# A change to a kernel

A Trainium2 kernel in raw Bass. Each change is traced through the code before it is run; then its result is given, and at the end why.

## The inputs

The reference program's inputs, by name, type and shape:

~~~text
L0_attn_hidden_states: float32 [8, 512, 128]
L0_attn_Wq: float32 [128, 128]
L0_attn_Wk: float32 [128, 128]
L0_attn_Wv: float32 [128, 128]
L0_attn_Wlr: float32 [32, 128]
L0_attn_Wg: float32 [128, 128]
L0_attn_Wo: float32 [128, 128]
L0_attn_cq: float32 [128, 4]
L0_attn_ck: float32 [128, 4]
L0_attn_cv: float32 [128, 4]
L0_attn_W_in_init: float32 [1, 4, 16, 8]
L0_attn_W_out_init: float32 [1, 4, 16, 8]
L0_attn_ln_g: float32 [8]
L0_attn_ln_b: float32 [8]
L0_ffn_W_router: float32 [8, 128]
L0_ffn_W_gate: float32 [8, 512, 128]
L0_ffn_W_up: float32 [8, 512, 128]
L0_ffn_W_down: float32 [8, 128, 512]
L1_attn_in_proj_w: float32 [128, 512]
L1_attn_conv_w: float32 [256, 1, 4]
L1_attn_conv_b: float32 [256]
L1_attn_x_proj_w: float32 [256, 96]
L1_attn_dt_proj_w: float32 [64, 256]
L1_attn_dt_proj_b: float32 [256]
L1_attn_A_log: float32 [256, 16]
L1_attn_D_param: float32 [256]
L1_attn_out_proj_w: float32 [256, 128]
L1_ffn_gate_w: float32 [128, 8]
L1_ffn_gate_b: float32 [8]
L1_ffn_w1: float32 [8, 128, 512]
L1_ffn_b1: float32 [8, 512]
L1_ffn_w2: float32 [8, 512, 128]
L1_ffn_b2: float32 [8, 128]
~~~

## The kernel

This version passes the check below. Parts that the changes do not touch are left out, as marked.

~~~python
from contextlib import ExitStack
import concourse.bass as bass
from concourse import mybir
F32 = mybir.dt.float32
BF16 = mybir.dt.bfloat16
I32 = mybir.dt.int32
U32 = mybir.dt.uint32
ALU = mybir.AluOpType
ACT = mybir.ActivationFunctionType
AX_X = mybir.AxisListType.X
P = 128
B, L, D = 8, 512, 128
T = B * L
NT = T // P
G4 = NT // 4
H, HD, DI, CH = 16, 8, 4, 16
NCH = L // CH
E = 8
# ... lines 19 to 22 left out
CAP = int(1.25 * T / E)
CT = CAP // P
DIN, NS, DTR = 256, 16, 64
XD = DTR + 2 * NS
GD = DIN // P
# ... lines 28 to 32 left out
PARTS = ((0, SPLIT), (SPLIT, L))
EPS = 1e-5
SKIP = 1 << 20
def bc(ap, axis, n):
    a = ap.unsqueeze(axis)
    shape = list(a.shape)
    shape[axis] = n
# ... lines 40 to 64 left out
    def wait(self, n=None):
# ... lines 66 to 68 left out
    def link(self, ins):
        self.mark(ins)
        self.wait()
# ... lines 72 to 78 left out
def build(nc, d):
    with ExitStack() as ctx:
# ... lines 81 to 91 left out
        slots_x1 = dram("slots_x1", [E * CAP, D])
        slots_y1 = dram("slots_y1", [E * CAP, D])
        bc_scr = dram("bc_scr", [2 * 2 * NS, L])
        ps = ctx.enter_context(nc.psum_tensor("ps", [P, 8, 512], F32))
# ... lines 96 to 102 left out
        xn = sb("xn", [P, NT, D])
# ... lines 104 to 107 left out
        wproj = sb("wproj", [P, 4 * P])
# ... lines 109 to 116 left out
        cv = sb("cv", [P, 4, L])
        gateT = sb("gateT", [P, T])
        K = sb("K", [P, HD, L])
        V = sb("V", [P, HD, L])
        Q = sb("Q", [P, HD, L])
        O = sb("O", [P, HD, L])
        nrm = sb("nrm", [P, 2, L])
        LR = sb("LR", [P, 2, L])
# ... lines 125 to 132 left out
        sl_put = sb("sl_put", [P, 2, NT], I32)
# ... lines 134 to 145 left out
        route = Dispatch(O[:]), Dispatch(Q[:])
# ... lines 147 to 152 left out
        r = Region(xn[:])
# ... lines 154 to 158 left out
        LZ = r.take(2, L)
# ... lines 160 to 168 left out
        oT = (wu_a[:, E * F - B * SPLIT:E * F].rearrange("p (b t) -> p b t", b=B),
              wd_a[:, E * F - B * (L - SPLIT):E * F].rearrange("p (b t) -> p b t", b=B))
        gate_bt = gateT[:].rearrange("p (b t) -> p b t", b=B)
        groups = [(k, half) for k in range(L // P) for half in range(2)]
# ... lines 173 to 183 left out
        X = sb("X", [P, 2 * DI * HD])
        r = Region(wproj[:])
        KK, VC = r.take(2 * CH, HD), r.take(CH, HD)
        WI, WO = sb("WI", [P, 2, DI * HD]), sb("WO", [P, 2, DI * HD])
        MK, MQ, ZK, ZQ = (sb(n, [P, CH]) for n in ("MK", "MQ", "ZK", "ZQ"))
        M2, M3, Z2, Z3 = (sb(n, [P, 2 * DI]) for n in ("M2", "M3", "Z2", "Z3"))
        GR = sb("GR", [P, 4, DI * HD])
        seg = sb("seg", [P, DI * HD, CH + 1])
        r = Region(wg_a[:])
        w_inp, w_x1, w_dt1, w_o1 = r.take(2 * DIN), r.take(GD, XD), r.take(DIN), r.take(GD, D)
        conv_b1, dt_b1, d_1 = r.take(GD), r.take(GD), r.take(GD)
        a_neg, w_rt1, b_rt1, b_e1, b_e2 = r.take(GD, NS), r.take(E), r.take(E), r.take(E, FC), r.take(E)
        w_e2_odd, xg1_odd = r.take(FC, D), r.take(CT, D)
        w_cv = r.take(CONV, DIN)
        cw_rows = wu_a[:, 0:CONV * DIN].rearrange("p (k d) -> p k d", k=CONV)
        r = Region(wu_a[:])
        w_e1_even, w_e1_odd, w_e2_even, hid1 = r.take(F), r.take(F), r.take(FC, D), r.take(FC, CAP)
        r = Region(wd_a[:])
        xg1_even, xgT1, yg1, dA_far = r.take(CT, D), r.take(CAP), r.take(CT, D), r.take(4, L)
        w_e1, w_e2, xg1 = (w_e1_even, w_e1_odd), (w_e2_even, w_e2_odd), (xg1_even, xg1_odd)
        even_odd = [Region(K[:]), Region(gateT[:])]
        h1, res1, del1, dh1 = ([r.take(GD, L) for r in even_odd] for _ in range(4))
        r = Region(V[:])
        xd1, dA_near, sp1 = r.take(L), r.take(4, L), r.take(GD, L)
        r = Region(Q[:])
        st_g1, yc_g0, yo_g1 = r.take(2, L), r.take(4, L), r.take(2, L)
        r = Region(nrm[:])
        ye_g1 = r.take(L)
        st_g0 = LR[:]
        d_diag = upper[:], GR[:].rearrange("p a b -> p (a b)")
        yo_g1 = yo_g1[:, 0, :], yo_g1[:, 1, :], flat(seg[:])[:, 0:L]
        b_rows = cv[:]
# ... lines 216 to 227 stand in the diff
        consts_ready = sem("consts_ready")
        pool_order = sem("pool_order")
        zeroed = sem("zeroed")
        dve_order = sem("dve_order")
        act_order = sem("act_order")
        ln_var = sem("ln_var")
        ln_std = sem("ln_std")
        xn_ready = sem("xn_ready")
        xnT_ps = sem("xnT_ps")
        xnT_copied = sem("xnT_copied")
        proj_ps = sem("proj_ps")
        gate_ps = sem("gate_ps")
        lr_ps = sem("lr_ps")
        tap_first = sem("tap_first")
        taps_ready = sem("taps_ready")
        conv_done = sem("conv_done")
        silu_done = sem("silu_done")
        gate_copied = sem("gate_copied")
        lr_copied = sem("lr_copied")
        stored = [sem(f"stored{i}") for i in range(4)]
        lr_stored = [sem(f"lr_stored{k}") for k in range(2)]
        heads_loaded = sem("heads_loaded")
        squared = sem("squared")
        norm2 = sem("norm2")
        norm_root = sem("norm_root")
        lr_in = sem("lr_in")
        lr_log = sem("lr_log")
        logits_ps = sem("logits_ps")
        logits_ready = sem("logits_ready")
        probs_ready = sem("probs_ready")
        mask_ready = sem("mask_ready")
        ranks_ps = sem("ranks_ps")
        slots_ready = sem("slots_ready")
# ... lines 261 to 307 left out
        scattered1 = sem("scattered1")
# ... lines 309 to 315 left out
        sp_ready = sem("sp_ready")
        delta_ready = sem("delta_ready")
        b_used = sem("b_used")
        dA_ready = sem("dA_ready")
        scanned = sem("scanned")
        yc_ready = sem("yc_ready")
        bc_stored = sem("bc_stored")
        b_loaded = [sem(f"b_loaded{k}") for k in range(2)]
        inject0 = sem("inject0")
        dh_made = sem("dh_made")
        c_loaded = [sem(f"c_loaded{k}") for k in range(2)]
        y_paired = sem("y_paired")
        diag_ready = sem("diag_ready")
        y0_used = sem("y0_used")
        y1_used = sem("y1_used")
        yt_ready = sem("yt_ready")
        s1_ps = sem("s1_ps")
        s1_copied = sem("s1_copied")
        e1_loaded = [sem(f"e1_loaded{k}") for k in range(2)]
        moe_ps = sem("moe_ps")
        moe_out = sem("moe_out")
        y1_stored = sem("y1_stored")
        y1_gathered = [sem(f"y1_gathered{g}") for g in range(G4)]
        y1_scaled = sem("y1_scaled")
        own_g0 = sem("own_g0")
        own_g1 = sem("own_g1")
        out_ready = sem("out_ready")
        sp_log = sem("sp_log")
        sp_abs = sem("sp_abs")
        sp_exp = sem("sp_exp")
        res_ready = sem("res_ready")
        dh_ready = sem("dh_ready")
# ... lines 348 to 353 stand in the diff
            if not (isinstance(v, int) and v <= 0):
                eng.wait_ge(s, v)
        LAST = B - 1
        LAST_ORDER = (0, 1, 4, 5, 6, 2, 3, 7)
        def own(c):
            return c in (0, LAST)
        def product(c, g, n):
            if n < 0:
                c, n = c - 1, n + NS
            if own(c):
                return (own_g0, own_g1)[g], (NS if c else 0) + n + 1
            return (yc_ready, yc_g1_ready)[g], (c - 1) * NS + n + 1
        UNITS = NS // 2 + 1
        def units(c):
            return NS if own(c) else UNITS
        def units_before(c):
            return NS + (c - 1) * UNITS if c else 0
        def unit_ready(c, u):
            if own(c):
                return product(c, 1, u)
            if u < UNITS - 2:
                return y_paired, (c - 1) * (UNITS - 2) + u + 1
            return product(c, 1, u + NS - UNITS)
# ... lines 377 to 384 stand in the diff
        def delta_bank(r, g):
            return 6 if r else 7 - g
        def pq_of(eng, c):
            return eng.tensor_tensor(PQ, bc(Q[:, :, bass.ds(c * CH, CH)], 2, DI),
                                     bc(WI[:, 1, :].rearrange("p (D e) -> p e D", D=DI), 3, CH), ALU.mult)
        def op_of(eng):
            return eng.tensor_tensor(OP, bc(EQ, 2, HD), CS.rearrange("p (D e) l -> p D e l", D=DI)[:, :, :, 1:CH + 1], ALU.mult)
        block = ctx.enter_context(nc.Block())
        @block.sync
        def _(sp):
            for g in range(4):
                sp.dma_start(x[:, 8 * g:8 * g + 8, :],
                             d["x"].rearrange("(i p) c -> p i c", p=P)[:, 8 * g:8 * g + 8, :]).then_inc(x_loaded, 16)
            for dst, src in ((wproj[:], "wproj"), (wlr[:], "wlr"), (wo[:], "wo"),
                             (taps[:].rearrange("p a b -> p (a b)"), "taps"), (ln_gb[:], "ln_gb"), (wrt[:], "wrt"),
                             (X[:], "state0")):
                sp.dma_start(dst, d[src]).then_inc(w_loaded, 16)
            for dst, src in ((wg_a, "wg_a"), (wu_a, "wu_a"), (wd_a, "wd_a")):
                sp.dma_start(dst[:], d[src]).then_inc(we_loaded, 16)
            def heads_load(b):
                for w, dst in ((1, K), (2, V), (0, Q)):
                    cu = 3 * b + w
                    sp.wait_ge(stored[cu % 4], 16 * (cu // 4 + 1))
                    sp.dma_start(dst[b * H:(b + 1) * H, :, :],
                                 qkv_scr[w].rearrange("(h e) (b t) -> b h e t", h=H, b=B)[b]).then_inc(heads_loaded, 16)
                sp.wait_ge(lr_stored[b % 2], 16 * (b // 2 + 1))
                sp.dma_start(LZ[b * H:(b + 1) * H, :, :],
                             lr_scr.rearrange("(h j) (b t) -> b h j t", h=H, b=B)[b]).then_inc(heads_loaded, 16)
            sp.wait_ge(xn_ready, NT)
            for cu in range(NCU):
                b, w = divmod(cu, 3)
                sp.wait_ge(silu_done, cu + 1)
                sp.dma_start(qkv_scr[w, :, b * L:(b + 1) * L], cv[:, cu % 4, :]).then_inc(stored[cu % 4], 16)
                if w == 0 and b >= 1:
                    sp.wait_ge(lr_copied, b)
                    sp.dma_start(lr_scr[:, (b - 1) * L:b * L], LR[0:2 * H, (b - 1) % 2, :]).then_inc(lr_stored[(b - 1) % 2], 16)
# ... lines 421 to 423 left out
            sp.dma_start(lr_scr[:, (B - 1) * L:B * L], LR[0:2 * H, (B - 1) % 2, :]).then_inc(lr_stored[(B - 1) % 2], 16)
# ... lines 425 to 432 left out
            with sp.Fori(1, ROUTED_STEPS - 1) as c:
                for k in range(TPS):
                    sp.wait_ge(xg_used, c * TPS + (k + 1))
                    sp.dma_start(xg[:, k, :], slots_x[bass.ds((c + 1) * (TPS * P) + k * P, P), :]).then_inc(xg_loaded[k], 16)
                    sp.wait_ge(y_copied, c * TPS + (k + 2 - TPS))
                    sp.dma_start(slots_y[bass.ds((c - 1) * (TPS * P) + k * P, P), :], yg[:, k, :]).then_inc(y_stored[k], 16)
# ... lines 439 to 448 left out
            def turn(n):
                lo, hi = PARTS[n]
                sp.wait_ge(o_ready, n + 1)
                sp.dma_start(o_scr[n].rearrange("p (e t) -> p e t", e=HD), O[:, :, lo:hi]).then_inc(o_stored, 16)
# ... lines 453 to 460 left out
            def expert_loads(e, k):
                sp.dma_start(w_e1[k], d["w_e1"][bass.ds(e * P, P), :]).then_inc(e1_loaded[k], 16)
                sp.dma_start(flat(w_e2[k]), d["w_e2"][:, bass.ds(e * FC * D, FC * D)]).then_inc(e1_loaded[k], 16)
                sp.dma_start(xg1[k], slots_x1[bass.ds(e * CAP, CAP), :].rearrange("(i p) c -> p i c", p=P)).then_inc(e1_loaded[k], 16)
            def expert_store(e):
                sp.wait_ge(moe_out, e * PIECES + PIECES)
                sp.dma_start(slots_y1[bass.ds(e * CAP, CAP), :].rearrange("(i p) c -> p i c", p=P), yg1).then_inc(y1_stored, 16)
            def bc_store(r):
                sp.wait_ge(xd_copied, r + 1)
                sp.dma_start(bc_scr[2 * NS * (r % 2):2 * NS * (r % 2 + 1), :], xd1[DTR:XD, :]).then_inc(bc_stored, 16)
            def b_load(c, q):
                if q == 0:
                    sp.wait_ge(bc_stored, 16 * (c + 1))
                since(sp, b_used, c * NS + 2 * q - 2)
                pair = bc_scr.rearrange("(q n) t -> q (n t)", n=2)
                at = NS * (c % 2) + q
                sp.dma_start(b_rows[:, 2 * (q % 2):2 * (q % 2) + 2, :].rearrange("p n t -> p (n t)"),
                             pair[at:at + 1, :].partition_broadcast(P).rearrange("p o t -> p (o t)")).then_inc(b_loaded[q % 2], 16)
            def c_load(c, q):
                if q == 0:
                    sp.wait_ge(bc_stored, 16 * (c + 1))
                if 4 * c + q >= 2:
                    sp.wait_ge(*product(c, 1, 4 * q - 5))
                four = bc_scr.rearrange("(q n) t -> q (n t)", n=4)
                at = NS // 2 * (c % 2) + NS // 4 + q
                sp.dma_start(c_rows(c)[:, 4 * (q % 2):4 * (q % 2) + 4, :].rearrange("p n t -> p (n t)"),
                             four[at:at + 1, :].partition_broadcast(P).rearrange("p o t -> p (o t)")).then_inc(c_loaded[q % 2], 16)
            def row(c):
                for n in range(NS):
                    if n % 2 == 0 and n < NS - 2:
                        b_load(c, n // 2 + 1)
                    if n == 1 and c:
# ... lines 493 to 507 stand in the diff
                    for q in (piece_units(c, n - 1) if n else piece_units(c - 1, NS - 1) if c else ()):
                        e, p = divmod(q, PIECES)
                        if p == PIECES - 1:
                            expert_store(e)
                            if e + 2 < E:
                                expert_loads(e + 2, e % 2)
            bc_store(0)
            b_load(0, 0)
            c_load(0, 0)
            c_load(0, 1)
            for c in range(B):
                row(c)
            for k, g in enumerate(LAST_ORDER):
                sp.wait_ge(out_ready, k + 1)
                sp.dma_start(d["out"].rearrange("(i p) c -> p i c", p=P)[:, 4 * g:4 * g + 4, :], x[:, 4 * g:4 * g + 4, :]).then_inc(out_stored, 16)
            sp.wait_ge(out_stored, 16 * G4)
        @block.gpsimd
        def _(pool):
            o = Order(pool, pool_order)
            o.mark(pool.memset(ident[:], 0.0))
            o.mark(pool.memset(ones[:], 1.0))
            o.mark(pool.memset(zero, 0.0))
            o.mark(pool.memset(first_of_e[:], 1.0))
            o.link(pool.memset(seg[:], 1.0))
            pool.affine_select(out=ident[:], in_=ident[:], compare_op=ALU.not_equal, fill=1.0, base=0,
                               pattern=[[-1, P]], channel_multiplier=1).then_inc(consts_ready, 1)
            pool.affine_select(out=upper[:], in_=ones[:], compare_op=ALU.is_ge, fill=0.0, base=0,
                               pattern=[[1, P]], channel_multiplier=-1).then_inc(consts_ready, 1)
            pool.iota(iota_e[:], [[1, E]], base=0, channel_multiplier=0,
                      allow_small_or_imprecise_dtypes=True).then_inc(consts_ready, 1)
            pool.iota(iota_t[:], [[1, TILES_A]], base=0, channel_multiplier=0,
                      allow_small_or_imprecise_dtypes=True).then_inc(consts_ready, 1)
# ... lines 540 to 544 left out
            for r in range(E * CAP // (4 * P)):
                pool.dma_start(slots_x1[r * 4 * P:(r + 1) * 4 * P, :].rearrange("(p i) c -> p (i c)", p=P),
                               zero).then_inc(zeroed, 16)
            pool.wait_ge(zeroed, ZEROED)
            pool.wait_ge(slots_ready, 1)
            pool.wait_ge(xn_ready, NT)
            def scatter(lo, hi):
                for i in range(lo, hi):
                    for j in range(2):
                        pool.indirect_dma_start(out=slots_x, out_offset=bass.IndirectOffsetOnAxis(ap=sl_put[:, j, i:i + 1], axis=0),
                                                in_=xn[:, i, :], in_offset=None).then_inc(scattered, 16)
            tiles_before = NT // 2 - 2
            scatter(0, tiles_before)
            for c in range(FIRST):
                pool.wait_ge(rec_k, c + 1)
                scatter(tiles_before + (NT - tiles_before) * c // FIRST, tiles_before + (NT - tiles_before) * (c + 1) // FIRST)
            def q_product(c):
                pool.wait_ge(p3_ready, c)
                pool.wait_ge(q_ps, c)
                pq_of(pool, c).then_inc(pq_ready, 1)
            def o_product(c):
                pool.wait_ge(qh_ready, c + 1)
                pool.wait_ge(o_ps, c + 1)
                op_of(pool).then_inc(op_ready, 1)
            q_product(FIRST)
            with pool.Fori(FIRST, AFTER - 1) as c:
                o_product(c)
                q_product(c + 1)
            o_product(AFTER - 1)
            q_product(AFTER)
            def gather(lo, hi):
                for i in range(lo, hi):
                    for j, dst in enumerate((xn[:], xnT[:].rearrange("p (i c) -> p i c", c=D))):
                        pool.indirect_dma_start(out=dst[:, i, :], out_offset=None, in_=slots_y,
                                                in_offset=bass.IndirectOffsetOnAxis(ap=sl_put[:, j, i:i + 1], axis=0)
                                                ).then_inc(y_gathered[i // 4], 16)
            for k in range(TPS):
                pool.wait_ge(y_stored[k], 16 * (ROUTED_STEPS + 1))
            beside = 5
            for c in range(AFTER, NCH - 1):
                gather(beside * (c - AFTER), beside * (c - AFTER) + 2)
                o_product(c)
                q_product(c + 1)
                gather(beside * (c - AFTER) + 2, beside * (c + 1 - AFTER))
# ... lines 589 to 607 stand in the diff
                        pool.wait_ge(c_loaded[n // 4 % 2], c * 32 + (n // 8 * 16 + 16))
                    cn = c_rows(c)[:, n % 8, :]
                    pool.wait_ge(scanned, c * (GD * NS) + (GD * n + 1))
                    pool.wait_ge(y0_used, c * NS + (n - 3))
                    pool.tensor_tensor(yc_g0[:, n % 4, :], st_g0[:, n % 2, :], cn, ALU.mult).then_inc(yc_ready, 1)
                    u = n // 2 if n < NS - 2 else n - NS + UNITS
                    whole = n % 2 or n >= NS - 2
                    y = yo_g1[(units_before(c) + u) % 3] if whole else ye_g1
                    pool.wait_ge(scanned, c * (GD * NS) + (GD * n + 2))
                    if whole:
                        pool.wait_ge(y1_used, units_before(c) + u - 2)
                    else:
                        since(pool, y_paired, (c - 1) * (UNITS - 2) + u)
                    pool.tensor_tensor(y, st_g1[:, n % 2, :], cn, ALU.mult).then_inc(yc_g1_ready, 1)
                    if n % 2 and n < NS - 2:
                        pool.wait_ge(*product(c, 1, n))
                        pool.tensor_tensor(y, y, ye_g1, ALU.add).then_inc(y_paired, 1)
                    if n in (10, 11):
# ... lines 626 to 635 stand in the diff
            pool.wait_ge(inp_ps, B * 2 * GD)
            pool.wait_ge(scanned, LAST * GD * NS)
            pool.wait_ge(y0_used, LAST * NS)
            pool.wait_ge(y1_used, units_before(LAST))
            for g in LAST_ORDER:
                if g == 2:
                    pool.wait_ge(s1_ps, LAST)
                for i in range(4 * g, 4 * g + 4):
                    for j, dst in enumerate((y1_first, xnT[:].rearrange("p (i c) -> p i c", c=D))):
                        pool.indirect_dma_start(out=dst[:, i, :], out_offset=None, in_=slots_y1,
                                                in_offset=bass.IndirectOffsetOnAxis(ap=sl_get[:, j, i:i + 1], axis=0)
                                                ).then_inc(y1_gathered[g], 16)
        @block.tensor
        def _(pe):
            pe.wait_ge(consts_ready, 6)
            def logits(layer, tiles, w):
                for i in tiles:
                    m = pe.matmul(ps[:, logit_bank[layer], i * E:(i + 1) * E], xnT[:, i * P:(i + 1) * P], w, start=True, stop=True)
                return m
            def ranks(layer):
                pe.wait_ge(mask_ready, layer + 1)
                mk = route[layer].mask.rearrange("p i e -> p (i e)")
                pe.matmul(ps[:, rank_bank[layer], 0:NT * E], upper[:], mk, start=True, stop=True).then_inc(ranks_ps, 1)
                pe.matmul(ps[:, logit_bank[layer], 0:NT * E], ones[:], mk, start=True, stop=True).then_inc(ranks_ps, 1)
            for g in range(G4):
                if g >= 2:
                    pe.wait_ge(xnT_copied, g - 1)
                for j in range(4):
                    i = 4 * g + j
                    pe.wait_ge(xn_ready, i + 1)
                    t = pe.transpose(ps[:, g % 2, j * P:(j + 1) * P], xn[:, i, :], ident[:])
                t.then_inc(xnT_ps, 1)
            pe.wait_ge(w_loaded, 16 * 7)
            for b in range(B):
                rhs = xnT[:, b * L:(b + 1) * L]
                pe.wait_ge(xnT_copied, b + 1)
                for w in range(3):
# ... lines 673 to 675 left out
                    pe.matmul(ps[:, 2 + cu % 4, :], wproj[:, w * P:(w + 1) * P], rhs, start=True, stop=True).then_inc(proj_ps, 1)
# ... lines 677 to 679 left out
                pe.matmul(ps[:, 6, :], wproj[:, 3 * P:4 * P], rhs, start=True, stop=True).then_inc(gate_ps, 1)
# ... lines 681 to 684 left out
            pe.wait_ge(slots_ready, 1)
# ... lines 686 to 690 left out
            def up(c, k):
                n0 = c * TPS - FIRST * TPS
                off = pe.value_load(texp_i[0:1, bass.ds(n0 + k, 1)], min_val=0, max_val=(E - 1) * F)
                pe.wait_ge(xgT_copied, n0 + (k + 1))
                pe.matmul(ps[:, 1 + 2 * k, :], xgT[:, k, :], wg_a[:, bass.ds(off, F)], start=True, stop=True).then_inc(gu_ps, 1)
                pe.matmul(ps[:, 2 + 2 * k, :], xgT[:, k, :], wu_a[:, bass.ds(off, F)], start=True, stop=True).then_inc(gu_ps, 1)
# ... lines 697 to 701 left out
            def down(c, k):
                n0 = c * TPS - FIRST * TPS
                off = pe.value_load(texp_i[0:1, bass.ds(n0 + k, 1)], min_val=0, max_val=(E - 1) * F)
                pe.wait_ge(hidT_copied, n0 + (k + 1))
                pe.wait_ge(y_copied, n0 + (k + 1))
                for f in range(FC):
                    m = pe.matmul(ps[:, 0, 0:D], hidT[:, k, f * P:(f + 1) * P],
                                  wd_a[:, bass.ds(off + f * D, D)], start=(f == 0), stop=(f == FC - 1))
# ... lines 710 to 755 left out
            def o_mean(n, bank):
                lo, hi = PARTS[n]
                pe.wait_ge(o_copied, hi // CH + 1)
                over_e(O[:, :, lo:hi], bank, hi - lo).then_inc(o_mean_ps, 1)
# ... lines 760 to 769 left out
            def turn(g):
                pe.wait_ge(xn_ready, NT + 4 * g + 4)
                pe.wait_ge(s_used, g + 1)
                for j, i in enumerate(group_tiles(g)):
                    t = pe.transpose(ps[:, group_bank[g], j * P:(j + 1) * P], xn[:, i, :], ident[:])
# ... lines 775 to 799 left out
            def piece(q):
# ... lines 801 to 809 left out
                elif p < 10:
                    f, half = divmod(p - 2, 2)
                    m = pe.matmul(bank[:, 0:CAP // 2], w_e1[k][:, f * P:(f + 1) * P],
                                  xgT1[:, half * (CAP // 2):(half + 1) * (CAP // 2)], start=True, stop=True)
                elif p < 12:
                    half = p - 10
                    for f in range(FC):
                        m = pe.matmul(bank[:, 0:CAP // 2], w_e2[k][:, f, :],
                                      hid1[:, f, half * (CAP // 2):(half + 1) * (CAP // 2)], start=(f == 0), stop=(f == FC - 1))
# ... lines 819 to 822 left out
            def inner(r, g):
                bank = ps[:, in_bank(r, g), :]
                if g < GD:
                    for sh in range(CONV):
                        m = pe.matmul(bank[:, sh:L], w_cv[:, CONV - 1 - sh, g * P:(g + 1) * P], xnT[:, r * L:(r + 1) * L - sh],
                                      start=(sh == 0), stop=(sh == CONV - 1))
                else:
                    m = pe.matmul(bank, w_inp[:, g * P:(g + 1) * P], xnT[:, r * L:(r + 1) * L], start=True, stop=True)
# ... lines 831 to 838 left out
            def sum_g0(c, n):
                if n == 0:
                    since(pe, s1_copied, c)
# ... lines 842 to 928 left out
        def _(act):
# ... lines 930 to 936 left out
            for g in range(G4):
                act.wait_ge(xnT_ps, g + 1)
                act.activation(xnT[:, g * 512:(g + 1) * 512], ps[:, g % 2, :], ACT.Copy).then_inc(xnT_copied, 1)
# ... lines 940 to 943 left out
            for cu in range(NCU):
# ... lines 945 to 948 left out
                act.activation(cv[:, cu % 4, :], ps[:, 2 + cu % 4, :], ACT.Copy, scale=taps[:, w, 3:4]).then_inc(tap_first, 1)
                if cu >= 1:
                    silu(cu - 1)
                if w == 2:
                    act.wait_ge(gate_ps, b + 1)
                    act.activation(gateT[:, b * L:(b + 1) * L], ps[:, 6, :], ACT.Copy).then_inc(gate_copied, 1)
# ... lines 955 to 957 left out
                    act.activation(LR[0:2 * H, b % 2, :], ps[0:2 * H, 7, :], ACT.Copy).then_inc(lr_copied, 1)
# ... lines 959 to 976 left out
            def xT(c, k):
                act.wait_ge(xg_used, c * TPS - (FIRST * TPS - k - 1))
                act.activation(xgT[:, k, :], ps[:, 0, 0:P], ACT.Copy).then_inc(xgT_copied, 1)
# ... lines 980 to 982 left out
            def hT(c, k):
                act.wait_ge(hidT_ps, c * TPS - (FIRST * TPS - k - 1))
                act.activation(hidT[:, k, :], ps[:, 1 + 2 * k, :], ACT.Copy).then_inc(hidT_copied, 1)
            def y(c, k):
                act.wait_ge(y_ps, c * TPS - (FIRST * TPS - k - 1))
                act.wait_ge(y_stored[k], c * 16 - (FIRST - 1) * 16)
                act.activation(yg[:, k, :], ps[:, 0, 0:D], ACT.Copy).then_inc(y_copied, 1)
            def o_copy(c):
                act.wait_ge(o_ps, c + 2)
                act.activation(O[:, :, bass.ds(c * CH, CH)], ps[:, 7, 0:HD * CH].rearrange("p (d l) -> p d l", d=HD), ACT.Copy).then_inc(o_copied, 1)
            def packed(a, c, n):
                return a[:, :, bass.ds(c * CH, n * CH)].rearrange("p e t -> p t e")
            def step(c, here, before=False, after=False, start=False, last=False, early=None, late=None):
# ... lines 996 to 1011 left out
                if not last:
                    act.activation(VC, packed(V, c, 1), ACT.Copy).then_inc(v_packed, 1)
                    act.activation(KK, packed(K, c, 2), ACT.Copy).then_inc(k_packed, 1)
# ... lines 1015 to 1023 left out
                if not last:
# ... lines 1025 to 1030 left out
                if not last:
                    act.activation(VV.rearrange("p j (e l) -> p e j l", e=HD),
                                   V[:, :, bass.ds(c * CH, 2 * CH)].rearrange("p e (j l) -> p e j l", j=2), ACT.Copy).then_inc(v_pair, 1)
# ... lines 1034 to 1049 left out
            def o_square(n):
                lo, hi = PARTS[n]
                act.wait_ge(o_centred, n + 1)
                act.activation(o_sq[:, :, 0:hi - lo], O[:, :, lo:hi], ACT.Square).then_inc(o_squared, 1)
# ... lines 1054 to 1066 left out
            def decay_rates():
                act.wait_ge(w1_loaded, 16 * N_W1)
                o.link(act.activation(a_neg, a_neg, ACT.Exp))
                o.link(act.activation(a_neg, a_neg, ACT.Copy, scale=-1.0))
# ... lines 1071 to 1074 left out
            step(NCH - 1, False, last=True)
            o_copy(NCH - 1)
            def mix_silus(gs):
                for g in gs:
                    act.wait_ge(mix_ready, g + 1)
                    v = xn[:, 4 * g:4 * g + 4, :]
# ... lines 1081 to 1085 left out
            def xnT_copy(g):
                k, half = groups[g]
                act.wait_ge(xnT_ps, G4 + g + 1)
                act.activation(xnT[:].rearrange("p (b k t) -> p k b t", b=B, k=4)[:, k, 4 * half:4 * half + 4, :],
                               ps[:, group_bank[g], :].rearrange("p (b t) -> p b t", b=4), ACT.Copy).then_inc(xnT_copied, 1)
# ... lines 1091 to 1115 left out
            def piece(q):
# ... lines 1117 to 1119 left out
                if p < 2:
                    w = min(4, CT - 4 * p) * P
                    i = act.activation(xgT1[:, 4 * p * P:4 * p * P + w], bank[:, 0:w], ACT.Copy)
                elif p < 10:
                    f, half = divmod(p - 2, 2)
                    i = act.activation(hid1[:, f, half * (CAP // 2):(half + 1) * (CAP // 2)], bank[:, 0:CAP // 2], ACT.Relu,
                                       bias=b_e1[:, e, f:f + 1])
                elif p < 12:
                    half = p - 10
                    i = act.activation(yT1[:, half * (CAP // 2):(half + 1) * (CAP // 2)], bank[:, 0:CAP // 2], ACT.Identity,
                                       bias=b_e2[:, e:e + 1])
                else:
# ... lines 1132 to 1134 left out
                    i = act.activation(yg1[:, 4 * (p - 12):4 * (p - 12) + w, :], bank[:, 0:w * D].rearrange("p (i c) -> p i c", c=D), ACT.Copy)
# ... lines 1136 to 1148 left out
            def xd_copy(r, s):
                act.wait_ge(xd_ps, r + 1)
                since(act, bc_stored, 16 * r)
                act.activation(xd1[0:XD, :], ps[0:XD, 6, :], ACT.Copy).then_inc(xd_copied, 1)
# ... lines 1153 to 1157 left out
                for g in range(GD):
                    act.wait_ge(sp_abs, r * GD + (g + 1))
                    act.activation(sp1[:, g, :], sp1[:, g, :], ACT.Exp, scale=-1.0).then_inc(sp_exp, 1)
            def softplus_log(r, s):
                for g in range(GD):
                    act.wait_ge(sp_exp, r * GD + (g + 1))
                    act.activation(sp1[:, g, :], sp1[:, g, :], ACT.Ln, bias=1.0).then_inc(sp_log, 1)
            def decays(c, s, n):
                if n == 0:
                    act.wait_ge(delta_ready, c * GD + GD)
                for g in range(GD):
                    k = GD * n + g
                    since(act, scanned, c * (GD * NS) + (k - 7))
                    act.activation(dA(k), del1[s][:, g, :], ACT.Exp, scale=a_neg[:, g, n:n + 1]).then_inc(dA_ready, 1)
            def row(c, s):
                t = 1 - s
                r, r2 = c + 1, c + 2
                for n in range(NS):
                    if n + 2 < NS:
                        decays(c, s, n + 2)
                    elif c < LAST:
                        decays(r, t, n + 2 - NS)
                    if n == 4 and c:
                        s1_copy(c - 1)
                    if r < B:
                        if n == 4:
                            silus(r, t)
                        if n == 6:
                            xd_copy(r, t)
                        if n == 8:
                            softplus_parts(r, t, 0)
                        if n == 9:
# ... lines 1190 to 1209 stand in the diff
            xd_copy(0, 0)
            for g in range(GD):
                softplus_parts(0, 0, g)
            softplus_exp(0, 0)
            softplus_log(0, 0)
            decays(0, 0, 0)
            for g in range(GD):
                dh_copy(0, 0, g)
            for g in range(GD):
                taps1(1, 1, g)
            decays(0, 0, 1)
            for c in range(B):
                row(c, c % 2)
            def scale(g):
                act.wait_ge(y1_gathered[g], 16 * 8)
                for j, dst in enumerate((y1_first, xnT[:].rearrange("p (i c) -> p i c", c=D))):
                    for i in range(4 * g, 4 * g + 4):
                        a = act.activation(dst[:, i, :], dst[:, i, :], ACT.Copy, scale=w12[:, j, i:i + 1])
                a.then_inc(y1_scaled, 1)
            for g in LAST_ORDER[:2]:
                scale(g)
            s1_copy(B - 1)
            for k, g in enumerate(LAST_ORDER):
                if k + 2 < G4:
                    scale(LAST_ORDER[k + 2])
                act.wait_ge(mix_ready, G4 + k + 1)
                v = flat(y1_first)[:, g * 512:(g + 1) * 512]
                act.activation(v, v, ACT.Silu).then_inc(mix_silu, 1)
        @block.vector
        def _(dve):
            o = Order(dve, dve_order)
            tt = dve.tensor_tensor
            def layernorm():
# ... lines 1243 to 1251 left out
                for i in range(NT):
                    dve.tensor_scalar(xn[:, i, :], x[:, i, :], mv[:, i, 0:1], rstd[:, i:i + 1], ALU.subtract, ALU.mult).then_inc(xn_ready, 1)
            def dispatch(layer):
# ... lines 1255 to 1302 left out
                else:
                    o.link(dve.tensor_scalar(keep, rank, float(CAP), None, ALU.is_le))
                    o.link(dve.tensor_scalar(tl[:, 2, :], iota_e[:], float(CAP), -1.0, ALU.mult, ALU.add))
# ... lines 1306 to 1310 left out
                if layer == 0:
                    dve.tensor_copy(sl_put[:], slot[:]).then_inc(slots_ready, 1)
# ... lines 1313 to 1322 left out
                dve.tensor_copy(sl_put[:], slot[:]).then_inc(slots_ready, 1)
# ... lines 1324 to 1327 left out
            for cu in range(NCU):
                w, s = cu % 3, cu % 4
                dve.wait_ge(tap_first, cu + 1)
                for sh in (1, 2, 3):
                    i = dve.scalar_tensor_tensor(cv[:, s, sh:L], ps[:, 2 + s, 0:L - sh], taps[:, w, 3 - sh:4 - sh],
                                                 cv[:, s, sh:L], ALU.mult, ALU.add)
# ... lines 1334 to 1358 left out
            def keys_of(c):
                return K[:, :, bass.ds(c * CH, CH)]
# ... lines 1361 to 1376 left out
            def step(c, routed, first=False, last=False, alone=False, early=None, late=None):
                ts = bass.ds(c * CH, CH)
                kc, vc = K[:, :, ts], V[:, :, ts]
                lr_of = lambda j, c: LR[:, j, bass.ds(c * CH, 1)]
# ... lines 1381 to 1441 left out
                if last:
# ... lines 1443 to 1502 left out
            def o_centre(n):
                lo, hi = PARTS[n]
                dve.wait_ge(o_mean_ps, n + 1)
                dve.scalar_tensor_tensor(O[:, :, lo:hi], bc(ps[:, (1, 0)[n], 0:hi - lo], 1, HD), -1.0 / HD, O[:, :, lo:hi],
# ... lines 1507 to 1511 left out
            def o_scale(n):
# ... lines 1513 to 1515 left out
                tt(O[:, :, lo:hi], O[:, :, lo:hi], bc(nrm[:, 0, lo:hi], 1, HD), ALU.mult).then_inc(o_ready, 1)
# ... lines 1517 to 1525 left out
            step(NCH - 1, False, last=True)
            o.wait()
            def combine(g):
                a, b2 = xn[:, 4 * g:4 * g + 4, :], xnT[:].rearrange("p (i c) -> p i c", c=D)[:, 4 * g:4 * g + 4, :]
# ... lines 1530 to 1533 left out
            def add_group(g):
                v, xs = by_group(xn[:], g), by_group(x[:], g)
# ... lines 1536 to 1549 left out
            def group_norm(g):
# ... lines 1551 to 1553 left out
                for i in group_tiles(g):
                    dve.tensor_scalar(xn[:, i, :], x[:, i, :], mv[:, i, 0:1], rstd[:, i:i + 1], ALU.subtract, ALU.mult).then_inc(xn_ready, 1)
# ... lines 1556 to 1596 left out
            def delta_sum(r, s, g):
                dve.wait_ge(sp_log, r * GD + (g + 1))
                tt(del1[s][:, g, :], del1[s][:, g, :], sp1[:, g, :], ALU.add).then_inc(delta_ready, 1)
            def delta_h(r, s, g):
                dve.wait_ge(delta_ready, r * GD + (g + 1))
                tt(dh1[s][:, g, :], del1[s][:, g, :], h1[s][:, g, :], ALU.mult).then_inc(dh_made, 1)
# ... lines 1603 to 1626 left out
                    since(dve, y0_used, c * NS + (n - 3))
                    tt(yc_g0[:, n % 4, :], st(n, 0), cn, ALU.mult).then_inc(own_g0, 1)
                    since(dve, y1_used, units_before(c) + n - 2)
                    tt(yo_g1[(units_before(c) + n) % 3], st(n, 1), cn, ALU.mult).then_inc(own_g1, 1)
                for n in range(NS):
                    inject(n, 0)
                    inject(n, 1)
                    if own(c) and n:
                        own_products(n - 1)
                    scan(n, 0)
                    scan(n, 1)
                    if n == 1 and c:
                        finish(c - 1, t)
                if own(c):
                    own_products(NS - 1)
            for g in range(GD):
                dve.tensor_scalar(d_diag[g], ident[:], d_1[:, g:g + 1], None, ALU.mult).then_inc(diag_ready, 1)
            for g in range(GD):
                delta_sum(0, 0, g)
            for g in range(GD):
                delta_h(0, 0, g)
            for c in range(B):
                row(c, c % 2)
            finish(B - 1, 1)
            dve.wait_ge(s1_copied, B)
            last = None
            for k, g in enumerate((*LAST_ORDER, None)):
                if g is not None:
                    y1, y2 = (flat(a)[:, g * 512:(g + 1) * 512] for a in (y1_first, xnT[:]))
                    dve.wait_ge(y1_scaled, k + 1)
                    tt(y1, y1, y2, ALU.add).then_inc(mix_ready, 1)
                if last is not None:
# ... lines 1659 to 1665 stand in the diff
    import numpy as np
    c = np.ascontiguousarray
    a = {k: np.asarray(v) for k, v in inputs.items()}
    r = {}
    r["x"] = c(a["L0_attn_hidden_states"].reshape(T, D))
    r["wproj"] = c(np.concatenate([a[f"L0_attn_W{n}"].T for n in "qkvg"], axis=1))
    r["wlr"] = c(a["L0_attn_Wlr"].T)
    r["wo"] = c(a["L0_attn_Wo"].T)
    r["taps"] = c(np.concatenate([a["L0_attn_cq"], a["L0_attn_ck"], a["L0_attn_cv"]], axis=1))
    r["ln_gb"] = c(np.stack([np.tile(a["L0_attn_ln_g"], H), np.tile(a["L0_attn_ln_b"], H)], axis=1))
    st = np.concatenate([a[n][0].transpose(1, 0, 2).reshape(H, DI * HD) for n in ("L0_attn_W_in_init", "L0_attn_W_out_init")], axis=1)
    r["state0"] = c(np.tile(st, (B, 1)))
    r["wrt"] = c(a["L0_ffn_W_router"].T)
    r["wg_a"] = c(a["L0_ffn_W_gate"].transpose(2, 0, 1).reshape(D, E * F))
    r["wu_a"] = c(a["L0_ffn_W_up"].transpose(2, 0, 1).reshape(D, E * F))
    r["wd_a"] = c(a["L0_ffn_W_down"].reshape(E, D, FC, P).transpose(3, 0, 2, 1).reshape(P, E * FC * D))
    r["w_in1"] = c(a["L1_attn_in_proj_w"])
    rows = lambda m: c(m.reshape(GD, P, -1).transpose(1, 0, 2).reshape(P, -1))
    for n, k in (("w_x1", "x_proj_w"), ("w_o1", "out_proj_w"), ("conv_b1", "conv_b"),
                 ("dt_b1", "dt_proj_b"), ("d_1", "D_param"), ("a_log", "A_log")):
        r[n] = rows(a["L1_attn_" + k])
    r["conv_rows"] = c(a["L1_attn_conv_w"].reshape(DIN, CONV).T.reshape(1, CONV * DIN))
    r["w_dt1"] = c(a["L1_attn_dt_proj_w"])
    r["w_rt1"] = c(a["L1_ffn_gate_w"])
    r["b_rt1"] = c(a["L1_ffn_gate_b"].reshape(1, E))
    r["b_e1"] = c(a["L1_ffn_b1"].reshape(E, FC, P).transpose(2, 0, 1).reshape(P, E * FC))
    r["b_e2"] = c(a["L1_ffn_b2"].T)
    r["w_e1"] = c(a["L1_ffn_w1"].reshape(E * D, F))
    r["w_e2"] = c(a["L1_ffn_w2"].reshape(E, FC, P, D).transpose(2, 0, 1, 3).reshape(P, E * FC * D))
    return r
def kernel(**inputs):
    import numpy as _np
# ... lines 1698 to 1707 left out
    return _np.asarray(got).reshape(B, L, D)
~~~

## The check

Each version is built for the chip and then run in the instruction-level simulator with its race detector on. The run must end, and the outputs must be finite and agree with the reference within bounds. A version can fail by a data race, a semaphore race, a deadlock, NaN or inf, wrong values, a read of memory that it has not written, or a refusal by the build. The simulator fills memory that was never written with NaN and refuses most reads of bytes that still belong to an earlier tile.

## Change 1, to the kernel above

~~~diff
--- before.py
+++ after.py
@@ -216,12 +216,14 @@
         c_first = O[:].rearrange("p e t -> p (e t)").rearrange("p (n t) -> p n t", t=L)
         c_later = xn[:].rearrange("p i c -> p (i c)").rearrange("p (n t) -> p n t", t=L)
         def c_rows(c):
-            return c_later if c else c_first
+            return c_later if c > 1 else c_first
         yT1 = xgT1
         y1_first = K[:].rearrange("p e t -> p (e t)").rearrange("p (i c) -> p i c", c=D)
         def dA(k):
             return (dA_near, dA_far)[k // 4 % 2][:, k % 4, :]
-        s1 = O[:].rearrange("p e t -> p (e t)")
+        s1_later = O[:].rearrange("p e t -> p (e t)")
+        def s1_of(c):
+            return s1_later[:, c * L:(c + 1) * L] if c else wproj[:]
         x_loaded = sem("x_loaded")
         w_loaded = sem("w_loaded")
         we_loaded = sem("we_loaded")
@@ -348,6 +350,7 @@
         yc_g1_ready = sem("yc_g1_ready")
         N_W1 = 13
         PIECES = 14
+        ROW1_START = 6
         NCU = 3 * B
         ZEROED = 16 * (TILES_A // 4 + E * CAP // (4 * P))
         def since(eng, s, v):
@@ -377,8 +380,10 @@
         def piece_units(c, n):
             if own(c):
                 return ()
-            twice = (2, 11, 13) if c <= 4 else (11, 13)
-            q = (c - 1) * 19 - max(c - 5, 0) + n + sum(m < n for m in twice)
+            if c == 1:
+                return (n - ROW1_START,) if n >= ROW1_START else ()
+            twice = (2, 6, 9, 10, 11) if c <= 3 else (2, 6, 9, 11)
+            q = NS - ROW1_START + (c - 2) * 20 + min(c - 2, 2) + n + sum(m < n for m in twice)
             return (q, q + 1) if n in twice else (q,)
         def in_bank(r, g):
             return (6, 7, 7, 6)[g] if r == 0 else 7 if (r, g) == (1, 1) else 6
@@ -493,15 +498,15 @@
                         c_load(c, 1)
                     if n == 5:
                         c_load(c, 2)
+                    if n == 4 and c == 1:
+                        sp.wait_ge(scattered1, 16 * 2 * NT)
+                        for k in range(2):
+                            expert_loads(k, k)
                     if n == 7 and c < LAST:
                         bc_store(c + 1)
                     if n == 9:
                         c_load(c, 3)
                     if n == 13 and c < LAST:
-                        if c == 0:
-                            sp.wait_ge(scattered1, 16 * 2 * NT)
-                            for k in range(2):
-                                expert_loads(k, k)
                         c_load(c + 1, 0)
                     if n == 14 and c < LAST:
                         b_load(c + 1, 0)
@@ -589,19 +594,24 @@
             gather(beside * (NCH - 1 - AFTER), NT)
             for g in range(G4):
                 pool.wait_ge(y_gathered[g], 16 * 8)
-            pool.wait_ge(slots_ready, 2)
-            pool.wait_ge(xn_ready, 2 * NT)
-            for i in range(NT):
-                for j in range(2):
-                    pool.indirect_dma_start(out=slots_x1, out_offset=bass.IndirectOffsetOnAxis(ap=sl_put[:, j, i:i + 1], axis=0),
-                                            in_=xn[:, i, :], in_offset=None, bounds_check=E * CAP - 1,
-                                            oob_is_err=False).then_inc(scattered1, 16)
             def delta_sum(r, s, g):
                 pool.wait_ge(sp_log, r * GD + (g + 1))
                 pool.tensor_tensor(del1[s][:, g, :], del1[s][:, g, :], sp1[:, g, :], ALU.add).then_inc(delta_ready, 1)
             def delta_h(r, s, g):
                 pool.wait_ge(delta_ready, r * GD + (g + 1))
                 pool.tensor_tensor(dh1[s][:, g, :], del1[s][:, g, :], h1[s][:, g, :], ALU.mult).then_inc(dh_made, 1)
+            pool.wait_ge(slots_ready, 2)
+            pool.wait_ge(xn_ready, 2 * NT)
+            for i in range(NT):
+                if i == 3 * NT // 4:
+                    for g in range(GD):
+                        delta_sum(1, 1, g)
+                    for g in range(GD):
+                        delta_h(1, 1, g)
+                for j in range(2):
+                    pool.indirect_dma_start(out=slots_x1, out_offset=bass.IndirectOffsetOnAxis(ap=sl_put[:, j, i:i + 1], axis=0),
+                                            in_=xn[:, i, :], in_offset=None, bounds_check=E * CAP - 1,
+                                            oob_is_err=False).then_inc(scattered1, 16)
             def row(c, s):
                 for n in range(NS):
                     if n % 4 == 0:
@@ -626,10 +636,6 @@
                         delta_sum(c + 1, 1 - s, n - 10)
                     if n in (12, 13):
                         delta_h(c + 1, 1 - s, n - 12)
-            for g in range(GD):
-                delta_sum(1, 1, g)
-            for g in range(GD):
-                delta_h(1, 1, g)
             for c in range(1, LAST):
                 row(c, c % 2)
             pool.wait_ge(y1_stored, 16 * (E + 1))
@@ -1190,20 +1196,20 @@
                             softplus_parts(r, t, 1)
                             softplus_exp(r, t)
                             softplus_log(r, t)
+                    if c < LAST and n == NS - 1:
+                        for g in range(GD):
+                            dh_copy(r, t, g)
                     if r2 < B and n in (13, 15):
                         taps1(r2, s, n // 15)
                     for q in piece_units(c, n):
                         piece(q)
-                if c < LAST:
-                    for g in range(GD):
-                        dh_copy(r, t, g)
             def dh_copy(r, s, g):
                 act.wait_ge(dh_made, r * GD + (g + 1))
                 since(act, (inject0, b_used)[g], r * NS)
                 act.activation(ps[:, 2 + g, :], dh1[s][:, g, :], ACT.Copy).then_inc(dh_ready, 1)
             def s1_copy(c):
                 act.wait_ge(s1_ps, c + 1)
-                act.activation(s1[:, bass.ds(c * L, L)], ps[:, 4, :], ACT.Copy).then_inc(s1_copied, 1)
+                act.activation(s1_of(c), ps[:, 4, :], ACT.Copy).then_inc(s1_copied, 1)
             for g in range(GD):
                 taps1(0, 0, g)
             silus(0, 0)
@@ -1659,7 +1665,7 @@
                     v = flat(y1_first)[:, last * 512:(last + 1) * 512]
                     xs = x[:, 4 * last:4 * last + 4, :].rearrange("p i c -> p (i c)")
                     dve.wait_ge(mix_silu, G4 + k)
-                    o.link(tt(v, v, s1[:, last * 512:(last + 1) * 512], ALU.mult))
+                    o.link(tt(v, v, s1_of(last), ALU.mult))
                     tt(xs, xs, v, ALU.add).then_inc(out_ready, 1)
                 last = g
 def host(inputs):
~~~

### Trace

1. The hunks, in order.
- `c_rows(1)` moves from `xn` to `O`.
- `s1` becomes `s1_of`: block 0 in `wproj`, blocks 1..7 in `O`.
- `ROW1_START = 6` and a new `piece_units` schedule (SP, ACT, and PE by unseen lines).
- SP: the `scattered1` wait and the first two `expert_loads` move from row 0, n=13 to row 1, n=4.
- Pool: the helpers move up; `delta_sum(1,1,g)` and `delta_h(1,1,g)` run before scatter tile i=24, not after tile 31.
- ACT: `dh_copy` moves from the row's end to n=15, ahead of `taps1` and the pieces of that step.
- `s1_copy` and the final DVE multiply use `s1_of`.

2. Shapes. `s1_later` is [128, 4096]; block c is columns 512c..512c+511. `wproj` is `[P, 4 * P]` = 512 fp32 columns, equal to `ps[:, 4, :]` and to `v`. `last` runs over `LAST_ORDER`, Python integers. ACT reads PSUM and writes SBUF, which is legal. No SBUF is added.

3. Does block 0 in `wproj` hit live data? Printed users are the projection weights and `KK`, `VC` (256 + 128 columns), all layer 0. `s1_copy(0)` runs at ACT row 1, n=4 after `s1_ps >= 1`, which stands on all of row 0. The layer 0 recurrence lies behind that through x, the norm and `xnT`. The reader waits `s1_copied >= B` on DVE. Whether an unprinted region also lies in `wproj` cannot be seen. Closed on printed lines.

4. C rows of row 1 in `O`. Row n uses block n % 8.
- `c_load(1, 0)` at row 0, n=13 waits `product(1, 1, -5)` = (`own_g1`, 12). Products 8..11 have read blocks 0..3, and g0 products precede on the same DVE stream.
- `c_load(1, 1)` waits product(0,1,15), `own_g1 >= 16`: blocks 4..7 free.
- `c_load(1, 2)` waits product(1,1,3), `c_load(1, 3)` product(1,1,7): the row's own reuse.
The `c_loaded` counts depend on c and q, not on the buffer. Holds.

5. Does any s1 block land on C rows still read? `s1_copy(0)` comes during row 1, while `O` block 0 holds C rows 0/8 of row 1; it goes to `wproj`, so no overlap. `s1_copy(1)` at ACT row 2, n=4 writes `O` block 1, holding row 1's C row 9. It waits `s1_ps >= 2`. That matmul consumes the finished y of row 1, which sums all sixteen products of both groups, so the Pool reads are over. Row 2 reads `c_later`. Its loads go to `xn`. Later copies follow the same order.

6. First overwrite of `xn`. It used to be `c_load(1, 0)`, just after the `scattered1` wait. Now it is `c_load(2, 0)` at row 1, n=13. SP passed `sp.wait_ge(scattered1, 16 * 2 * NT)` at row 1, n=4, so all 64 scatters (1024 counts) have landed. The full count is the point where the Trainium skill's DMA page says data has landed. `c_load(1, 1..3)` ahead of or around the wait touch only `O`. The moved wait still covers what it must.

7. Expert loads. They read `slots_x1` and follow the wait in program order. Piece 0 is now at row 1, n=6. SP order in row 1: `c_load(1,1)` at n=1, experts at n=4, `c_load(1,2)` at n=5. Could SP stall at n=4 block Pool's scatter? Pool's scatter needs `slots_ready`, `xn_ready` and, at i=24, `sp_log` 3 and 4. Those come from ACT row 0, n=9, fed by `xd_copy(1)` and PE; none needs SP row 1. No cycle.

8. Piece numbers.
- c=1: n=6..15 gives q=0..9.
- c=2: base 10; n=2 gives 12,13; n=3 gives 14; n=15 gives 10+15+5 = 30.
- c=3: base 10+20+1 = 31, last 51.
- c=4: base 10+40+2 = 52, last 52+15+4 = 71.
- c=5: 72..91. c=6: 92..111.
Total 112 = 8*14, no gap or repeat. SP sees q=13 at row 2, n=3, stores expert 0 and loads expert 2; expert 2's first piece is q=28, row 2, n=13. q=27 (n=12) is handled at n=13, before expert 3's q=42 in row 3. q=111 is seen at row 7, n=0 via `piece_units(c - 1, NS - 1)`. Good.

9. Pool mid-scatter deltas. `delta_sum(1,1,g)` waits `sp_log` 3, 4; `delta_h` waits `delta_ready` 3, 4. Could Pool's increments pass for DVE's row 0 ones? `sp_log` 3 is produced by ACT after `decays(0,0,0)`, which waited `delta_ready >= 2`; DVE had finished. For `dh_made`, ACT's `dh_copy(0,0,g)` already consumed 1 and 2 before row 0. Operands are fp32 in SBUF (`del1[1]`, `dh1[1]` inside `gateT`, 4*2*512 = 4096 columns); the scatter reads `xn` and `sl_put`. Disjoint. ACT's `decays(1, 1, 0)` at row 0, n=14 needs these counts and gets them earlier than before.

10. `dh_copy` at n=15. It waits `dh_made` r*2+g+1 and `inject0` / `b_used` r*16, so banks 2 and 3 are rewritten only after all sixteen injects of row c. Is there a cycle now that `taps1` and the n=15 piece come later? Pool supplies `delta_h` at n=12, 13. DVE's inject 15 follows scan 14, whose decays ACT issued at n=12. Scan 14 reuses the state slot of product 12, and product 12 waits `y0_used` 9, i.e. PE sums through product 8. PE reaches that well before anything that needs ACT's n=15 piece. For row 0, Pool's `delta_h(1)` is independent. No cycle in printed lines.

11. New double steps at n=6, 9 and 10. PE's second piece of a step can need ACT's first piece of it. At n=6 ACT first runs `xd_copy`, waiting `xd_ps`; at n=9 it runs `softplus_parts(r, t, 1)`. If PE issued the matching matmul after its pieces of that step, both would wait. The PE row lines are left out, so this order cannot be judged. At n=11 a double existed; n=10 has no ACT work beyond decays, needing scans only up to about n-2. Open, with no fault shown.

12. Tail. The last gathers wait `y1_stored >= 16 * (E + 1)`, and stores still end at row 7, n=0. Gathers fill `y1_first` (`K`) and `xnT`, not `wproj` or `O`; block 0 survives from row 1 to the final multiply.

13. Weighing. No printed line yields a race, wrong value or cycle. The riskiest access is `c_load(2, 0)` into `xn`, closed by the `scattered1` wait at row 1, n=4; next is `s1_copy(1)` over row 1's C rows, closed by `s1_ps >= 2`. The residual doubt is a deadlock at the new doubled steps, or an unseen tenant of `wproj`. The forecast is a pass.

Verdict before the run: it passes the check (chance of passing: 80 in 100).

### Result

The version passed the check. It also gave the right result on a Trainium2 chip.

## Why change 1 passed

A near version failed with a data race:

~~~text
RaceCondition: Single-core race (core 0)
WRITE(xn) without proper synchronization with prior op READ(xn) that updates scattered1 to 32, but this WRITE only waited on scattered1 >= 0. Both are SDMA packets (numbered per (queue, engine) ring, over the whole run, in the order their producers registered them): prior is packets on SWDGE queue 0 (qPoolDynamic) engines 0,1,2,3,4,5,6,7,8,9,10,11,12,13,14,15 (#157 on engine 0); current is packets on HWDGE queue of SP (qSPDynamicHW) engines 0,1,2,3,4,5,6,7,8,9,10,11,12,13,14,15 (#257 on engine 0): different DMA queues, and nothing but a waited semaphore orders packets across queues. Remedy: wa [cut]
[cut]
~~~

From that version to this one:

~~~diff
--- before.py
+++ after.py
@@ -217,10 +217,12 @@
         c_later = xn[:].rearrange("p i c -> p (i c)").rearrange("p (n t) -> p n t", t=L)
         def c_rows(c):
-            return c_later if c else c_first
+            return c_later if c > 1 else c_first
         yT1 = xgT1
         y1_first = K[:].rearrange("p e t -> p (e t)").rearrange("p (i c) -> p i c", c=D)
         def dA(k):
             return (dA_near, dA_far)[k // 4 % 2][:, k % 4, :]
-        s1 = O[:].rearrange("p e t -> p (e t)")
+        s1_later = O[:].rearrange("p e t -> p (e t)")
+        def s1_of(c):
+            return s1_later[:, c * L:(c + 1) * L] if c else wproj[:]
         x_loaded = sem("x_loaded")
         w_loaded = sem("w_loaded")
@@ -1208,5 +1210,5 @@
             def s1_copy(c):
                 act.wait_ge(s1_ps, c + 1)
-                act.activation(s1[:, bass.ds(c * L, L)], ps[:, 4, :], ACT.Copy).then_inc(s1_copied, 1)
+                act.activation(s1_of(c), ps[:, 4, :], ACT.Copy).then_inc(s1_copied, 1)
             for g in range(GD):
                 taps1(0, 0, g)
@@ -1664,5 +1666,5 @@
                     xs = x[:, 4 * last:4 * last + 4, :].rearrange("p i c -> p (i c)")
                     dve.wait_ge(mix_silu, G4 + k)
-                    o.link(tt(v, v, s1[:, last * 512:(last + 1) * 512], ALU.mult))
+                    o.link(tt(v, v, s1_of(last), ALU.mult))
                     tt(xs, xs, v, ALU.add).then_inc(out_ready, 1)
                 last = g
~~~

The riskiest point is the first overwrite of `xn` while the `scattered1` DMAs still read it. The wait `sp.wait_ge(scattered1, 16 * 2 * NT)`, 1024, now stands in row 1 at n=4, but `c_load(1, 0)` is issued in row 0 at n=13. The line `return c_later if c > 1 else c_first` sends that load to `O`. The first C load into `xn` becomes `c_load(2, 0)` at row 1, n=13, after the full wait.

In the near version `c_later if c else c_first` put row 1's C rows in `xn`. The message reports a WRITE(xn) from SP's queue that waited only on `scattered1 >= 0`, against a Pool-queue read that brings the count to 32, a scatter of tile 0. The writer is likely `c_load(1, 0)`; its blocks 0 to 3 cover tiles 0 to 15.

With row 1 in `O`, `s1_copy(0)` at row 1, n=4 would write `O` block 0, where C row 0 and then row 8 live. `s1_of(0)` moves it to `wproj`; that collision was not run. `s1_copy(1)` writes block 1 only after `s1_ps >= 2`, when row 1's products have been summed.

The rule is in the message and the Trainium skill's DMA page: different queues are ordered by a waited completion semaphore, at its full count.

The trace in hindsight. Steps 4 to 6 decided it: `c_load(1, 0)` goes to `O`, block 0 of s1 goes to `wproj`, and `c_load(2, 0)` follows the 1024 wait. Recounted: product(1, 1, -5) is `own_g1` 12, and the pieces end at 111 = 8*14 - 1. Step 11's list of new double steps leaves out n=2, which becomes double in rows 5 and 6. Step 11 rested on the left-out PE row, and step 3 left an unseen tenant of `wproj` open. The run settles both for the checker: no deadlock at the doubled steps and no clash in `wproj`. The chip run gave the right result as well.

To carry over. When a wait on another queue's DMA reads of a buffer is moved later in a queue, list every DMA of that queue between the old and new place and check that none writes that buffer. When one is redirected to another buffer, check the other tenants of that buffer over the same span.
